# A change to a kernel

A Trainium2 kernel in raw Bass. Each change is traced through the code before it is run; then its result is given, and at the end why.

## The inputs

From the reference program:

~~~python
kernel_name = 'mk_hybrid_d2_jaxref_r8_c460b9'
~~~

The reference program's inputs, by name, type and shape:

~~~text
L0_attn_a_x: float32 [1, 2048, 256]
L0_attn_a_Wq: float32 [256, 256]
L0_attn_a_Wk: float32 [256, 256]
L0_attn_a_Wv: float32 [256, 256]
L0_attn_a_Wo: float32 [256, 256]
L0_attn_b_Wq: float32 [256, 256]
L0_attn_b_Wk: float32 [256, 256]
L0_attn_b_Wv: float32 [256, 256]
L0_attn_b_Wo: float32 [256, 256]
L0_ffn_w_gate: float32 [1024, 256]
L0_ffn_w_up: float32 [1024, 256]
L0_ffn_w_down: float32 [256, 1024]
L1_attn_a_W_attn: float32 [256, 768]
L1_attn_a_W_proj: float32 [256, 256]
L1_attn_a_lambda_q1: float32 [256]
L1_attn_a_lambda_k1: float32 [256]
L1_attn_a_lambda_q2: float32 [256]
L1_attn_a_lambda_k2: float32 [256]
L1_attn_b_Wkv: float32 [256, 64]
L1_attn_b_Wkup: float32 [64, 256]
L1_attn_b_Wvup: float32 [64, 256]
L1_attn_b_Wq: float32 [256, 256]
L1_attn_b_Wqr: float32 [256, 64]
L1_attn_b_Wkr: float32 [64, 64]
L1_attn_b_Wo: float32 [256, 256]
L1_ffn_weight: float32 [256, 256]
L1_ffn_scale: float32 [256]
~~~

## The kernel

This version passes the check below. Parts that the changes do not touch are left out, as marked.

~~~python
from contextlib import ExitStack
import numpy as np
import concourse.bass as bass
from concourse import mybir
F32 = mybir.dt.float32
F32R = mybir.dt.float32r
BF16 = mybir.dt.bfloat16
I32 = mybir.dt.int32
ALU = mybir.AluOpType
ACT = mybir.ActivationFunctionType
AX = mybir.AxisListType
P = 128
T, D, HID = 2048, 256, 1024
H, DH = 16, 16
NB = T // P
CH = 512
NC = T // CH
BPC = CH // P
KD = D // P
# ... lines 20 to 26 left out
ROPE = 64
LATENT = 64
LN_EPS = 1e-5
EPS = 1e-7
LOWEST = -3.0e38
# ... lines 32 to 48 left out
    def next(self):
        self.k += 1
        return self.base + self.k
class Layer:
    def __init__(self, name, causal, zeros, rope, sem):
        self.name, self.causal, self.zeros, self.rope = name, causal, zeros, rope
# ... lines 55 to 77 left out
        self.pieces = []
# ... lines 79 to 87 left out
        self.slot_free = [s(f"slot_free{i}") for i in range(SLOTS)]
# ... lines 89 to 102 left out
        for step in self.steps:
# ... lines 104 to 111 left out
        steps, left = self.steps[:at + 1] + [("hand",)], list(pieces)
        for step in self.steps[at + 1:]:
# ... lines 114 to 120 left out
        self.steps = steps
        self.pieces = [x for x in pieces if x]
    def diagonal(self, u):
        _, c, sb, off = self.units[u]
        return self.causal and sb >= BPC * c
    def plan(self):
        width = lambda u: (CH - self.units[u][3]) / CH
        ones, done_at, turned = [], [], None
        values = [] if self.causal else [(0.0, ("val", n, i)) for n in range(NB // 2) for i in range(2)]
# ... lines 130 to 143 left out
        done_at.append(sum(x[0] for x in ones))
# ... lines 145 to 159 left out
        whole = run
# ... lines 161 to 171 left out
        steps, late, run, given, at = [], [], 0.0, 0.0, 0
        rests = list(REST_ORDER) if self.zeros else []
        for cost, step in twos:
# ... lines 175 to 194 left out
            if step[0] == "pv" and step[1] in self.chunk_last:
                assert not late
                cell = self.chunk_last.index(step[1])
                steps.append(("save", cell))
# ... lines 199 to 212 stand in the diff
    ctx = ExitStack()
    with ctx:
# ... lines 215 to 223 left out
        HT = sb("HT", [P, NC, KD, CH])
        ON = HT[:].rearrange("p c k t -> p (c k t)").rearrange("p (b d) -> p b d", d=D)
        VO = sb("VO", [P, NB * H * VW + 2 * DH - VW])
        VALL = VO[:, 0:NB * H * VW].rearrange("p (b h d) -> p b h d", h=H, d=VW)
        VALUES = VALL[:, :, :, 0:DH]
# ... lines 229 to 231 left out
        QF = sb_at("QF", [P, 2 * NP * T], F32, q_at)
        k_at = next_offset()
        KR = sb("KR", [P, 2 * NP * T], F32R)
        KF = sb_at("KF", [P, 2 * NP * T], F32, k_at)
        PF = sb("PF", [P, SETS * HG * CH])
        PT = PF[:].rearrange("p (u j t) -> p u j t", u=SETS, j=HG)
        wa_at = next_offset()
        WA = sb("WA", [P, 6144])
# ... lines 240 to 243 left out
        WC = sb("WC", [P, 3072])
# ... lines 245 to 262 left out
        NW = sb("NW", [P, 8, BPC])
        LAM = sb("LAM", [P, 8])
        QSC = sb("QSC", [P, 1])
        SEL = sb("SEL", [P, 2])
        PS = ctx.enter_context(nc.psum_tensor("PS", [P, 8 * CH], F32))
        bank = lambda b, n=CH, o=0: PS[:, b * CH + o:b * CH + o + n]
# ... lines 269 to 273 left out
        Y2_LOW = QF[:, 3072:4096].rearrange("p (b d) -> p b d", d=D)
        TH = PF[:, 0:1024].rearrange("p (x t) -> p x t", x=2)
        TA = PF[:, 1024:2048].rearrange("p (x t) -> p x t", x=2)
        Y2 = PF[:, 2048:3072].rearrange("p (b d) -> p b d", d=D)
        CUM = PF[:, 2048:4096].rearrange("p (x k t) -> p x k t", x=2, k=KD)
        CKV = PF[0:LATENT, 3072:4096].rearrange("p (x t) -> p x t", x=2)
        VH = PF[:, 4096:5120].rearrange("p (k t) -> p k t", k=KD)
        VS = PF[:, 5120:6144].rearrange("p (x t) -> p x t", x=2)
        STG = [PF[:, o:o + 2 * CH].rearrange("p (i t) -> p i t", i=2) for o in (4096, 5120, 2048, 3072)]
# ... lines 283 to 288 left out
        COS = KF[0:ROPE, 4096:4096 + T]
        SIN = KF[0:ROPE, 4096 + T:4096 + 2 * T]
        RA = WA[0:ROPE, 5120:6144].rearrange("p (x t) -> p x t", x=2)
# ... lines 292 to 299 left out
        W2 = {"q": sq(WC, 0), "o": sq(WC, 512)}
        WN = sq(WC, 1024)
        SCALE = WC[:, 1536:1792]
        WKV = WC[:, 1792:1920].rearrange("p (k n) -> p k n", k=KD)
        WQR = [WC[:, 1920 + 128 * i:2048 + 128 * i].rearrange("p (k n) -> p k n", k=KD) for i in range(2)]
        WKR = [WC[0:LATENT, 2176 + 64 * i:2240 + 64 * i] for i in range(2)]
        WKUP = WC[0:LATENT, 2304:2560]
        WVUP = WC[0:LATENT, 2560:2816]
# ... lines 308 to 327 left out
        rope_tab_in = sem("rope_tab_in")
        const_ready = sem("const_ready")
        gp = sem("gp")
        d_ready, d_free = sem("d_ready"), sem("d_free")
        a_ready, a_free = sem("a_ready"), sem("a_free")
# ... lines 333 to 335 left out
        high_ready = sem("high_ready")
        rope_ready = sem("rope_ready")
        rope_split = sem("rope_split")
# ... lines 339 to 341 left out
        parts_out = [sem(f"parts_out{i}") for i in range(len(STG))]
        k_in = [sem(f"b_k_in{c}") for c in range(NC)]
        q_in = [sem(f"b_q_in{c}") for c in range(NC)]
        n2_ready, n2_tanh = sem("n2_ready"), sem("n2_tanh")
        lam_dots, lam_exp, lam_done = sem("lam_dots"), sem("lam_exp"), sem("lam_done")
# ... lines 347 to 349 left out
        vc = sem("vc")
# ... lines 351 to 359 left out
        HAS_NORM = {"in", "o0", "ffn", "lin", "o1", "hyp", "o2"}
        def with_norms(steps):
            found, pending = [], None
            for k, c in steps:
                found.append((k, c))
                if pending is not None:
                    found.append(("nt", pending))
# ... lines 367 to 381 stand in the diff
        N_TRANSPOSED = 16
# ... lines 383 to 410 stand in the diff
                    use(A_AT, a_used, 4 + len(A_AT) % 4)
# ... lines 412 to 424 stand in the diff
        STACK_DMAS = 16 * 12
        ROW_DMAS = 16 * 8
        ROPE_DMAS = 16 * 8
        PARTS_ORDER = {"p0": [("q", 0), ("q", 1), ("k", 0), ("k", 1)], "p1": [("k", 0), ("q", 0), ("k", 1), ("q", 1)]}
        PARTS_ORDER["p2"] = PARTS_ORDER["p0"]
        STACK_IN = {"a": NC, "b": 0, "c": NC}
        part_at, part_uses = [], [0] * len(STG)
# ... lines 432 to 437 left out
        passed = {n: sem(f"passed_{n}") for n in ("sp", "pool", "dve")}
# ... lines 439 to 441 left out
        def _(sp):
# ... lines 443 to 461 left out
            def stored(n):
                i, uses = part_at[n]
                sp.wait_ge(parts_out[i], 16 * (uses + 1))
            def project_b(c, d0):
                t = slice(c * CH, (c + 1) * CH)
                for i, (w, e) in enumerate(PARTS_ORDER["p1"]):
                    n = parts.next() - 1
                    parts_b[c, w, e] = n
                    sp.wait_ge(d_free, d0 + i + 1)
# ... lines 471 to 475 left out
                if c < NC - 1:
                    load_b("k", c)
            def load_b(w, c):
# ... lines 479 to 485 stand in the diff
                if L.rope:
                    tiles += [(scr_r[w][:, :, t], ROPE) for w in "qk"]
                for i, (dst, rows) in enumerate(tiles):
                    if i == 0 and c > 0:
# ... lines 490 to 496 stand in the diff
                    if (kind, c, i) == ("p0", 1, 0):
                        sp.wait_ge(a_free, wt_done)
                        sp.wait_ge(const_ready, N_CONST)
                    if c > 0:
                        load_chunk(L, c - 1, range(3 * i // len(tiles), 3 * (i + 1) // len(tiles)))
                        if L.rope and i < 4:
                            load_rope(L, c - 1, range(i, i + 1))
                parts_at[L.name, c] = parts.k
# ... lines 505 to 534 left out
            def attention_steps(L):
# ... lines 536 to 543 left out
                for at, step in enumerate(L.steps):
# ... lines 545 to 547 left out
                    if L.rope and step[0] == "max" and L.jobs[step[1]][1] == NP - 1:
                        n = step[1] // NP + AR_RING
                        if len(L.tiles) <= n < n_tiles:
                            for slot, uses in L.taken[at]:
                                sp.wait_ge(L.slot_free[slot], uses)
# ... lines 553 to 556 left out
                    if step[0] == "rope":
                        n = step[1]
# ... lines 559 to 565 stand in the diff
                        if i == 0:
                            if g > 1:
                                sp.wait_ge(L.pv_done, (g - 1) * L.n_group)
                            elif L.zeros:
                                for n in REST_ORDER:
                                    slot, uses = L.slot_at["rest", n][0]
                                    sp.wait_ge(L.slot_free[slot], uses)
# ... lines 573 to 606 left out
            for kind, steps in PROGRAM:
                if steps is None:
                    attention(att[kind])
                    if kind == "A":
# ... lines 611 to 616 left out
                        for i in range(2):
                            for h in range(2):
                                o = half * (h if i == 0 else 1 - h)
                                dst = slice(o, o + half)
                                src = slice(half * h, half * (h + 1))
# ... lines 622 to 640 stand in the diff
        def _(pool):
            g_ = nc.gpsimd
            order = Count()
            def link(ins):
                ins.then_inc(gp, 1)
                pool.wait_ge(gp, order.next())
# ... lines 647 to 676 left out
            def attention_steps(L):
                for step in L.steps:
# ... lines 679 to 692 left out
                    if step[0] == "score" and L.diagonal(step[1]):
                        _, u, q = step
# ... lines 695 to 700 left out
            for kind, steps in PROGRAM:
                if steps is None:
                    L = att[kind]
                    if L.zeros:
                        suffixes()
                        pool.sem_inc(L.rest_used, 2)
# ... lines 707 to 713 stand in the diff
                        for n, w in enumerate(("q", "k")):
                            for i in range(2):
                                dst = W1A[w].rearrange("p k (h i d) -> p k h i d", i=2, d=DH // 2)[:, :, :, i, :]
                                o = (2 * i + n) * half
                                src = WAT[:, :, o:o + half].rearrange("p k (h d) -> p k h d", d=DH // 2)
                                for kk in range(KD):
                                    g_.tensor_copy(dst[:, kk], src[:, kk]).then_inc(perm_done, 1)
        @block.tensor
        def _(pe):
            mm = nc.tensor.matmul
            nd, na = Count(), Count()
            def d_bank():
# ... lines 726 to 731 stand in the diff
                if before:
                    pe.wait_ge(a_free, before)
                return b
            def over_k(dst, left, right, n=KD):
                for k in range(n):
                    ins = mm(dst, left(k), right(k), start=k == 0, stop=k == n - 1)
                return ins
# ... lines 739 to 742 left out
            def weight_transposes():
# ... lines 744 to 751 left out
                for m in range(0, HID // P, 2):
# ... lines 753 to 755 left out
                    ins.then_inc(a_ready, 1)
                for w in ("q", "k", "v", "o"):
                    b = a_bank()
                    for i in range(4):
# ... lines 760 to 766 stand in the diff
                    if j == 0:
                        norm_of[c] = norms.next() - 1
                        pe.wait_ge(norm_ready, norms.k)
                    b = a_bank()
                    for i in range(BPC):
# ... lines 772 to 783 stand in the diff
                    half_rows(j - KD, lambda kk, i: x[:, kk, blk(i)], lambda kk: OUTW[k][:, kk, :], KD, d_bank, d_ready)
                if k in ("hyp", "hypout") and j < KD:
# ... lines 786 to 791 stand in the diff
            def half_rows(h, left, right, n_k, ring, ready):
                b = ring()
                for i in range(2):
                    ins = over_k(bank(b, D, i * D), lambda k: left(k, 2 * h + i), right, n_k)
                ins.then_inc(ready, 1)
            def main(k, c, d0, a0):
                if k == "wt":
# ... lines 799 to 808 stand in the diff
                pe.wait_ge(a_free, HT_AT[norm_of[c]])
                if k in ("p0", "p1"):
                    L, W, _ = PROJ[k]
# ... lines 812 to 815 left out
                    for w, e in PARTS_ORDER[k]:
                        b = d_bank()
# ... lines 818 to 842 stand in the diff
                            b = d_bank()
                            over_k(bank(b), lambda kk: W[:, kk, m * P:(m + 1) * P], ht).then_inc(d_ready, 1)
                    for h in range(BPC // 2):
                        b = d_bank()
                        for i in range(2):
                            for m in range(HID // P):
                                if h == 0 and i == 0:
                                    pe.wait_ge(d_free, d0 + 2 * m + 2)
# ... lines 851 to 878 left out
            def attention(L):
# ... lines 880 to 882 left out
                for at, step in enumerate(L.steps):
# ... lines 884 to 964 left out
                    if step[0] == "pv":
                        u = step[1]
                        g, c, sb_, off = L.units[u]
                        first, last = u in L.chunk_first, u in L.chunk_last
                        if first and u > 0:
                            pe.wait_ge(L.out_saved, g * NC + c)
# ... lines 971 to 974 left out
                        for j in range(HG):
                            ins = mm(PS[32 * j:32 * j + 2 * DH, 7 * CH + off:8 * CH], v_tile(sb_, HG * g + j), PT[:, u % SETS, j, off:CH],
# ... lines 977 to 991 stand in the diff
            sc = nc.scalar
            na, nd = Count(), Count()
            c_tanh, c_v, c_n2 = Count(), Count(), Count()
            def take(dst, src_of, scale=1.0, rows=P):
                n = na.next() - 1
                act.wait_ge(a_ready, n + 1)
                src = src_of(A_AT[n][0])
# ... lines 999 to 1004 stand in the diff
                        for m in range(2):
                            take(w[:, k, m * CH:(m + 1) * CH], bank).then_inc(a_free, 1)
                for m in range(4):
                    take(WDT[:, 2 * m:2 * m + 2, :], lambda b: bank(b).rearrange("p (m d) -> p m d", d=D)).then_inc(a_free, 1)
                for w in ("q", "k", "v", "o"):
                    take(WL[w], lambda b: bank(b).rearrange("p (k e) -> p k e", k=KD)).then_inc(a_free, 1)
            def main(k, c, d0, a0):
                if k == "wt":
                    weight_copies()
                if k == "lin":
                    for e in range(KD):
                        n = c_v.next()
# ... lines 1017 to 1054 stand in the diff
                        act.wait_ge(d_ready, d0 + 2 * m + 1)
                        if n > 2:
# ... lines 1057 to 1067 stand in the diff
                    take(HT[:, c, j, :], bank).then_inc(a_free, 1)
            parts, rope_parts = Count(), Count()
            gates = []
            for kind, steps in PROGRAM:
                if steps is None:
                    L = att[kind]
                    act.sem_inc(L.out_read, 1)
                    for step in L.steps:
# ... lines 1076 to 1093 left out
                        if step[0] == "rest":
                            slot, uses = L.slot_at[step][0]
# ... lines 1096 to 1099 left out
                        if step[0] == "val" and step[2] == 1:
                            b0 = 2 * step[1]
                            take(VALUES[:, b0:b0 + 2].rearrange("p b h d -> p (b h) d"),
                                 lambda b: bank(b).rearrange("p (x d) -> p x d", d=DH)).then_inc(a_free, 1)
                        if step[0] == "piece":
                            piece(*step[1:], low=True)
                        if step[0] == "save":
                            cell = step[1]
                            act.wait_ge(L.pv_done, L.chunk_last[cell] + 1)
# ... lines 1109 to 1116 stand in the diff
            order = Count()
            nd = Count()
            c_tanh, c_parts, c_n2, c_ropes = Count(), Count(), Count(), Count()
# ... lines 1120 to 1124 left out
            def bank_in():
                n = nd.next() - 1
                dve.wait_ge(d_ready, n + 1)
                return D_AT[n][0]
# ... lines 1129 to 1136 left out
            def norm(c):
                n = norms.next() - 1
                link(*[v.bn_stats(ST[:, i, :], X[:, BPC * c + i, :]) for i in range(BPC)])
                link(*[v.bn_aggr(MV[:, i, :], ST[:, i, :]) for i in range(BPC)])
                link(v.tensor_scalar(NW[:, 0, :], MV[:, :, 1], LN_EPS, None, ALU.add))
                rsqrt(NW[:, 1, :], NW[:, 0, :], NW[:, 2, :])
                if n >= 2:
                    dve.wait_ge(a_free, HT_AT[n - 2])
                for i in range(BPC):
                    ins = v.tensor_scalar(lnh(n)[:, i, :], X[:, BPC * c + i, :], MV[:, i, 0:1], NW[:, 1, i:i + 1],
                                          ALU.subtract, ALU.mult)
                ins.then_inc(norm_ready, 1)
            def residual(c, halves=range(2)):
                for h in halves:
# ... lines 1151 to 1153 left out
                    ins.then_inc(d_free, 1)
                    order_x(ins)
            def order_x(ins):
                dve.wait_ge(d_free, nd.k)
            def low_part(rows, n, src, factor):
                dve.wait_ge(high_ready, n + 1)
                stg = STG[part_at[n][0]]
# ... lines 1161 to 1192 stand in the diff
                        bg = bank_in()
                        dve.wait_ge(tanh_ready, n)
                        v.scalar_tensor_tensor(out=TA[:, n % 2, :], in0=TH[:, n % 2, :], scalar=1.0, in1=bank(bg),
                                               op0=ALU.add, op1=ALU.mult).then_inc(d_free, 1)
                        dve.wait_ge(d_free, nd.k)
                        bu = bank_in()
                        v.scalar_tensor_tensor(out=GT[:, m, :], in0=TA[:, n % 2, :], scalar=0.5, in1=bank(bu),
                                               op0=ALU.mult, op1=ALU.mult).then_inc(d_free, 1)
                    residual(c)
                if k == "lin":
                    for e in range(KD):
# ... lines 1204 to 1214 left out
                        ins = v.scalar_tensor_tensor(out=VH[:, e, :], in0=bank(b), scalar=float(D) ** 0.5 / T, in1=CUM[:, c % 2, e, :],
                                                     op0=ALU.mult, op1=ALU.mult)
                        ins.then_inc(d_free, 1)
# ... lines 1218 to 1239 stand in the diff
                    link(v.tensor_tensor(NW[:, 3, :], NW[:, 0, :], NW[:, 1, :], ALU.mult))
                    v.tensor_scalar(NW[:, 4, :], NW[:, 3, :], EPS, None, ALU.max).then_inc(n2_ready, 1)
# ... lines 1242 to 1248 stand in the diff
                    link(v.tensor_scalar(NW[:, 7, :], NW[:, 7, :], EPS, None, ALU.max))
                    link(v.reciprocal(NW[:, 7, :], NW[:, 7, :]))
                    link(v.tensor_scalar(NW[:, 7, :], NW[:, 7, :], MAX_NORM, 1.0, ALU.mult, ALU.min))
                    link(v.tensor_tensor(NW[:, 7, :], NW[:, 7, :], NW[:, 6, :], ALU.mult))
                    done = []
                    for i in range(BPC):
                        x = X[:, BPC * c + i, :]
                        done.append(v.scalar_tensor_tensor(out=x, in0=y2[:, i, :], scalar=NW[:, 7, i:i + 1], in1=x,
                                                           op0=ALU.mult, op1=ALU.add))
                    if k == "hypout":
                        done[-1].then_inc(x_done, 1)
# ... lines 1260 to 1266 stand in the diff
                found = {}
                def clink(ins):
                    ins.then_inc(L.chain, 1)
                    dve.wait_ge(L.chain, chain.next())
                for at, step in enumerate(L.steps):
                    if step[0] in ("mtr", "otr", "rope"):
                        slot, uses = L.slot_at[step][0]
                        dve.wait_ge(L.slot_ready[slot], uses)
# ... lines 1275 to 1363 left out
            def attention(L):
# ... lines 1365 to 1368 left out
                if L.rope:
                    dve.wait_ge(a_free, A_COUNT[L_KEY[L.name]])
                attention_steps(L)
            for kind, steps in PROGRAM:
                if steps is None:
                    if kind == "A":
                        dve.wait_ge(const_ready, N_CONST)
# ... lines 1376 to 1388 stand in the diff
          "L0b_q": "L0_attn_b_Wq", "L0b_k": "L0_attn_b_Wk", "L0b_v": "L0_attn_b_Wv", "L0b_o": "L0_attn_b_Wo",
          "gate": "L0_ffn_w_gate", "up": "L0_ffn_w_up", "down": "L0_ffn_w_down", "attn": "L1_attn_a_W_attn",
# ... lines 1391 to 1411 left out
~~~

## The check

Each version is built for the chip and then run in the instruction-level simulator with its race detector on. The run must end, and the outputs must be finite and agree with the reference within bounds. A version can fail by a data race, a semaphore race, a deadlock, NaN or inf, wrong values, a read of memory that it has not written, or a refusal by the build. The simulator fills memory that was never written with NaN and refuses most reads of bytes that still belong to an earlier tile. The race detector takes semaphore waits and drains, with what follows from them, as order. Queue order serves between TensorE's matmuls and transposes, except in the row-tile case below; on another engine it does not order a compute instruction's write after an earlier compute instruction's read, whatever the distance. It also counts as data races, when nothing orders them, two engines on one PSUM bank and 32-partition quadrant, reads included; two matmuls from different row tiles of one tiling mode into one bank and quadrant; and two Pool instructions in which different Q7 cores both read or both write the same 16 partitions, the cores being counted from each operand's start partition. A wait on an engine's compute instruction covers its earlier compute instructions. Most reads of SBUF or PSUM bytes last written under another tensor's name are refused, padding included.

## Change 1, to the kernel above

~~~diff
--- before.py
+++ after.py
@@ -199,14 +199,36 @@
                 late.append((run + 3.0, ("otr", cell)))
         steps += [x for _, x in ones[at:]]
         self.steps = steps + [x for _, x in late]
-N_PARTS = {"o0": 4, "o1": 4, "o2": 4, "hyp": 3, "hypout": 3, "nt": 2}
+_T, _M, _R, _V = (0, 1), (1, 0), (2, 0), (0, 2)
+PARTS = {"nt": [_T, _T], "p2": [(1, 1), _M, _M, _M, _R, _R, _V]}
+PARTS.update({k: [_T, _T, _M, _M, (0, 0)] for k in ("o0", "o1", "o2")})
+PARTS.update({"hyp": [_M, _M, (0, 0), (0, 0), (0, 0)], "hypout": [_M, _M, (0, 0), (0, 0)]})
 def tail_pieces(o, last, more):
-    whole = lambda k, c, n: [(k, c, j) for j in range(n)]
-    out = lambda c: [(o, c, 0), (o, c, 1), (o, c, 2), None, (o, c, 3), None]
-    hyp = lambda c: [(last, c, 0), None, (last, c, 1), None]
-    return out(0) + out(1) + whole("nt", 0, 2) + hyp(0) + out(2) + [(last, 0, 2)] + whole("nt", 1, 2) + more
-TAIL = {"b": tail_pieces("o1", "hyp", []),
-        "c": tail_pieces("o2", "hypout", [("hypout", 1, 0), None, ("hypout", 1, 1), ("nt", 2, 0), ("nt", 2, 1), ("hypout", 1, 2)])}
+    out = lambda c: [(o, c, 0), (o, c, 1), (o, c, 2), None, (o, c, 3), (o, c, 4)]
+    turn = lambda c: [("nt", c, 0), ("nt", c, 1)]
+    hyp = lambda c: [(last, c, 0), None, (last, c, 1), (last, c, 2)]
+    found = out(0) + out(1) + turn(0) + hyp(0) + out(2) + turn(1)
+    if more:
+        found += hyp(1) + [(last, 0, 3)] + turn(2) + hyp(2) + [(last, 1, 3)]
+    return found
+TAIL = {"b": tail_pieces("o1", "hyp", False), "c": tail_pieces("o2", "hypout", True)}
+def among(steps, others):
+    found = []
+    for x in steps:
+        found.append(x)
+        if others:
+            found.append(others.pop(0))
+    return found + others
+def openings():
+    found = [("hyp", 0, 3), ("hyp", 0, 4), ("nt", 2), ("o1", 3, 0), ("o1", 3, 1), ("o1", 3, 2), ("o1", 3, 3), ("nt", 0)]
+    for c in range(NC):
+        p = [("p2", c, j) for j in range(len(PARTS["p2"]))]
+        h = [("hyp", c + 1, j) for j in range(5)] + [("nt", c + 1)] if c + 1 < NC else []
+        if c == 0:
+            h[2:2] = [("o1", 3, 4)]
+            h[4:4] = [("nt", 3)]
+        found += among(p, h)
+    return found
 TAKES = {"max": 2, "mtr": 1, "otr": 1, "rope": 1, "rest": 1}
 def build(nc, a, out):
     nc.disable_value_cache = True
@@ -367,15 +389,16 @@
                 pending = c if k in HAS_NORM else None
             assert pending is None
             return found
-        after_b = [("nt", 2), ("o1", 3), ("nt", 0), ("hyp", 1), ("p2", 0), ("nt", 3), ("hyp", 2), ("nt", 1), ("p2", 1), ("hyp", 3),
-                   ("nt", 2), ("p2", 2), ("nt", 3), ("p2", 3)]
-        after_c = [("o2", 3), ("hypout", 2), ("nt", 3), ("hypout", 3)]
+        def in_parts(steps):
+            return [y for x in steps for y in ([x] if len(x) == 3 or x[0] not in PARTS else [x + (j,) for j in range(len(PARTS[x[0]]))])]
+        after_b = in_parts(openings())
+        after_c = in_parts([("hypout", 2, 3), ("o2", 3), ("nt", 3), ("hypout", 3)])
         start = wave("in", "p0")
         start.insert(start.index(("p0", 0)) + 1, ("wt", 0))
         start.append(("rest", 0))
         middle = wave("o0", "ffn", "lin", "ffn")
         middle = middle[:-1] + [("p1", 0), ("p1", 1)] + middle[-1:] + [("p1", 2), ("p1", 3)] + each("v1")
-        PROGRAM = [("in", with_norms(start)), ("A", None), ("", with_norms(middle)), ("B", None),
+        PROGRAM = [("in", in_parts(with_norms(start))), ("A", None), ("", in_parts(with_norms(middle))), ("B", None),
                    ("", after_b), ("C", None), ("", after_c)]
         OUTW = {"o0": W0["o"], "o1": W1A["o"], "o2": W2["o"], "lin": WL["o"]}
         PROJ = {"p0": (L0, W0, T ** -0.5), "p1": (L1, W1A, None), "p2": (L2, W2, (DH + ROPE) ** -0.5)}
@@ -383,28 +406,32 @@
         TAIL_D, TAIL_A = (0, 1), 2
         BANKS = {"in": (0, 0), "wt": (0, N_TRANSPOSED), "rest": (0, 0), "p0": (4, 2), "p1": (4, 0), "v1": (0, 2), "p2": (8, 3), "o0": (2, 2), "o1": (2, 2), "o2": (2, 2),
                  "ffn": (18, 0), "lin": (6, 2), "hyp": (2, 0), "hypout": (2, 0)}
-        BANKS["nt"] = (0, KD)
         D_COUNT, A_COUNT, D_LAST, HT_AT = {}, {}, {}, []
         D_AT, A_AT, d_used, a_used, NORM_LOW = [], [], {}, {}, []
         def use(at, used, b):
             at.append((b, used.get(b, 0)))
             used[b] = len(at)
+        PART_D = {}
+        def turned_or_normed(k, j, low):
+            if k == "nt" and j == KD - 1:
+                HT_AT.append(len(A_AT))
+            if k in HAS_NORM and j in (None, 4):
+                NORM_LOW.append(low)
         for kind, steps in PROGRAM:
             if steps is None:
                 D_COUNT[kind], A_COUNT[kind], D_LAST[kind] = len(D_AT), len(A_AT), dict(d_used)
                 for k, c, j in att[kind].pieces:
-                    if k == "nt" or k in ("o1", "o2") and j < KD:
+                    d_banks, a_banks = PARTS[k][j]
+                    for _ in range(d_banks):
+                        use(D_AT, d_used, TAIL_D[len(D_AT) % 2])
+                    for _ in range(a_banks):
                         use(A_AT, a_used, TAIL_A)
-                    elif (k, j) not in (("hyp", 2), ("hypout", 2)):
-                        use(D_AT, d_used, TAIL_D[len(D_AT) % 2])
-                    if k == "nt" and j == KD - 1:
-                        HT_AT.append(len(A_AT))
-                    if k in HAS_NORM and j == N_PARTS[k] - 1:
-                        NORM_LOW.append(True)
+                    turned_or_normed(k, j, True)
                 continue
-            for i, (k, c) in enumerate(steps):
-                steps[i] = (k, c, len(D_AT), len(A_AT))
-                d_banks, a_banks = BANKS[k]
+            for i, (k, c, *j) in enumerate(steps):
+                d0, a0 = len(D_AT), len(A_AT)
+                steps[i] = (k, c, *j, d0, a0)
+                d_banks, a_banks = PARTS[k][j[0]] if j else BANKS[k]
                 for _ in range(d_banks):
                     use(D_AT, d_used, len(D_AT) % 4)
                 for _ in range(a_banks):
@@ -412,13 +439,14 @@
                 if k == "wt":
                     wt_done = len(A_AT)
                 if k == "rest":
-                    rest_a0 = steps[i][3]
+                    rest_a0 = a0
                 if (k, c) == ("v1", 0):
-                    v1_a0 = steps[i][3]
-                if k == "nt":
-                    HT_AT.append(len(A_AT))
-                if k in HAS_NORM:
-                    NORM_LOW.append(False)
+                    v1_a0 = a0
+                if k in ("p0", "p1"):
+                    PART_D[k, c] = [d0 + n for n in range(4)]
+                if k == "p2":
+                    PART_D.setdefault((k, c), []).extend(range(d0, len(D_AT)))
+                turned_or_normed(k, j[0] if j else None, False)
         lnh = lambda n: (LNH_LOW if NORM_LOW[n] else LNH)[:, n % 2]
         L_KEY = {"a": "A", "b": "B", "c": "C"}
         block = ctx.enter_context(nc.Block())
@@ -479,7 +507,7 @@
                 stored(parts_b[c, w, 0])
                 load_stacks(L1, 0, 0, slice(c * CH, (c + 1) * CH), range(3), (w,), {"q": q_in, "k": k_in}[w][c])
             parts_b = {}
-            def project(kind, c, d0):
+            def project(kind, c):
                 L = PROJ[kind][0]
                 t = slice(c * CH, (c + 1) * CH)
                 tiles = [(scr[L.name, w][:, e * P:(e + 1) * P, t], P) for w, e in PARTS_ORDER[kind]]
@@ -490,7 +518,7 @@
                         parts_in_dram(L, c - 1)
                     n = parts.next() - 1
                     if rows == P:
-                        sp.wait_ge(d_free, d0 + i + 1)
+                        sp.wait_ge(d_free, PART_D[kind, c][i] + 1)
                     else:
                         sp.wait_ge(rope_split, rope_parts.next())
                     store(n, dst, rows)
@@ -559,7 +587,7 @@
                         tb, i, s0, w = L.tiles[n]
                         sp.wait_ge(ar_made, n + 1)
                         sp.dma_start(scr_ar[tb, :, s0:s0 + w], AR[n % AR_RING][:, 0:w]).then_inc(ar_out[n % AR_RING], 16)
-                    if step[0] == "piece" and step[1:] == ("hypout", step[2], 2):
+                    if step[0] == "piece" and step[1:] == ("hypout", step[2], 3):
                         write_out(step[2])
                     if step[0] == "pv" and step[1] in stacks:
                         g, i = stacks[step[1]]
@@ -622,19 +650,19 @@
                                 sp.dma_start(WQR[i][:, :, dst], km(a["qr"])[:, :, src]).then_inc(w2_in, 16)
                                 sp.dma_start(WKR[i][:, dst], a["kr"][:, src]).then_inc(w2_in, 16)
                     continue
-                for k, c, d0, a0 in steps:
+                for k, c, *j, d0, a0 in steps:
                     if (k, c) == ("p1", 0):
                         sp.wait_ge(l1w_free, 1)
                         sp.dma_start(WAT, km(a["attn"])).then_inc(w1_in, 16)
-                    if (k, c) == ("p2", 0):
+                    if (k, c, *j) == ("p2", 0, 0):
                         sp.wait_ge(L1.pv_done, L1.n_unit)
                         sp.dma_start(COS, a["cos"]).then_inc(rope_tab_in, 16)
                         sp.dma_start(SIN, a["sin"]).then_inc(rope_tab_in, 16)
                     if k == "p1":
                         project_b(c, d0)
-                    elif k in PROJ:
-                        project(k, c, d0)
-                    if k == "hypout":
+                    elif k in PROJ and j in ([], [0]):
+                        project(k, c)
+                    if k == "hypout" and j == [3]:
                         write_out(c)
             sp.wait_ge(out_dma, 16 * NC)
         @block.gpsimd
@@ -707,7 +735,7 @@
                         pool.sem_inc(L.rest_ready, 4)
                     attention_steps(L)
                     continue
-                for k, c, d0, a0 in steps:
+                for k, c, *j, d0, a0 in steps:
                     if (k, c) == ("p1", 0):
                         pool.wait_ge(w1_in, 16)
                         half = D // 2
@@ -726,6 +754,8 @@
                 b, before = D_AT[nd.next() - 1]
                 if before:
                     pe.wait_ge(d_free, before)
+                if b in held:
+                    pe.wait_ge(*held.pop(b))
                 return b
             def a_bank():
                 b, before = A_AT[na.next() - 1]
@@ -760,7 +790,7 @@
                         ins = nc.tensor.transpose(bank(b, P, i * P), NATL[w][:, i % 2, (i // 2) * P:(i // 2 + 1) * P], IDF[:])
                     ins.then_inc(a_ready, 1)
             norms = Count()
-            norm_of, turned_at = {}, {}
+            norm_of, turned_at, latent_at, held = {}, {}, {}, {}
             def piece(k, c, j, low=False):
                 blk = lambda i: slice(i * P, (i + 1) * P)
                 if k == "nt":
@@ -772,12 +802,15 @@
                         ins = nc.tensor.transpose(bank(b, P, i * P), lnh(norm_of[c])[:, i, j * P:(j + 1) * P], IDF[:])
                     ins.then_inc(a_ready, 1)
                 if k in ("o0", "o1", "o2") and j < KD:
+                    if (j, c) == (0, NC - 1):
+                        for x in sorted(held):
+                            pe.wait_ge(*held.pop(x))
                     b = a_bank()
                     for i in range(BPC):
                         ins = nc.tensor.transpose(bank(b, P, i * P), ON[:, BPC * c + i, j * P:(j + 1) * P], IDF[:])
                     ins.then_inc(a_ready, 1)
                     turned_at[c] = na.k
-                if k in ("o0", "o1", "o2") and j >= KD:
+                if k in ("o0", "o1", "o2") and KD <= j < 2 * KD:
                     if j == KD:
                         pe.wait_ge(a_free, turned_at[c])
                     x = OT_LOW if low else OT[:, c % 2]
@@ -786,6 +819,32 @@
                     if j == 0:
                         pe.wait_ge(a_free, HT_AT[norm_of[c]])
                     half_rows(j, lambda kk, i: HT[:, c, kk, blk(i)], lambda kk: WN[:, kk, :], KD, d_bank, d_ready)
+                if k == "p2":
+                    W = W2
+                    ht = lambda kk: HT[:, c, kk, :]
+                    if j == 0:
+                        pe.wait_ge(a_free, HT_AT[norm_of[c]])
+                        b = a_bank()
+                        over_k(bank(b)[0:LATENT], lambda kk: WKV[:, kk, :], ht).then_inc(a_ready, 1)
+                        latent_at[c] = na.k
+                    if j < 2:
+                        b = d_bank()
+                        over_k(bank(b), lambda kk: W["q"][:, kk, j * P:(j + 1) * P], ht).then_inc(d_ready, 1)
+                    if j == 2:
+                        pe.wait_ge(a_free, latent_at[c])
+                    if j in (2, 3):
+                        b, e = d_bank(), j - 2
+                        mm(bank(b), WKUP[:, e * P:(e + 1) * P], CKV[:, c % 2, :], start=True, stop=True).then_inc(d_ready, 1)
+                    if j == 4:
+                        for i in range(2):
+                            b = d_bank()
+                            over_k(bank(b)[0:ROPE], lambda kk: WQR[i][:, kk, :], ht).then_inc(d_ready, 1)
+                    if j == 5:
+                        for i in range(2):
+                            b = d_bank()
+                            mm(bank(b)[0:ROPE], WKR[i], CKV[:, c % 2, :], start=True, stop=True).then_inc(d_ready, 1)
+                    if j == 6:
+                        token_major(lambda kk, i: CKV[:, c % 2, blk(i)], lambda kk: WVUP, 1, a_bank, a_ready)
             def token_major(left, right, n_k, ring, ready, wide=2):
                 for h in range(BPC // 2):
                     half_rows(h, left, right, n_k, ring, ready)
@@ -799,10 +858,6 @@
                     weight_transposes()
                     return
                 if k in ("rest", "v1", "in"):
-                    return
-                if k in N_PARTS:
-                    for j in range(N_PARTS[k]):
-                        piece(k, c, j)
                     return
                 ht = lambda kk: HT[:, c, kk, :]
                 blk = lambda i: slice(i * P, (i + 1) * P)
@@ -818,25 +873,6 @@
                         over_k(bank(b), lambda kk: W[w][:, kk, e * P:(e + 1) * P], ht).then_inc(d_ready, 1)
                     if k == "p0":
                         token_major(lambda kk, i: HT[:, c, kk, blk(i)], lambda kk: W["v"][:, kk, :], KD, a_bank, a_ready)
-                if k == "p2":
-                    L, W, _ = PROJ[k]
-                    b = a_bank()
-                    over_k(bank(b)[0:LATENT], lambda kk: WKV[:, kk, :], ht).then_inc(a_ready, 1)
-                    latent_done = na.k
-                    for e in range(KD):
-                        b = d_bank()
-                        over_k(bank(b), lambda kk: W["q"][:, kk, e * P:(e + 1) * P], ht).then_inc(d_ready, 1)
-                    pe.wait_ge(a_free, latent_done)
-                    for e in range(KD):
-                        b = d_bank()
-                        mm(bank(b), WKUP[:, e * P:(e + 1) * P], CKV[:, c % 2, :], start=True, stop=True).then_inc(d_ready, 1)
-                    for i in range(2):
-                        b = d_bank()
-                        over_k(bank(b)[0:ROPE], lambda kk: WQR[i][:, kk, :], ht).then_inc(d_ready, 1)
-                    for i in range(2):
-                        b = d_bank()
-                        mm(bank(b)[0:ROPE], WKR[i], CKV[:, c % 2, :], start=True, stop=True).then_inc(d_ready, 1)
-                    token_major(lambda kk, i: CKV[:, c % 2, blk(i)], lambda kk: WVUP, 1, a_bank, a_ready)
                 if k == "ffn":
                     for m in range(HID // P):
                         for W in (WGT, WUT):
@@ -977,15 +1013,21 @@
                                      start=first, stop=last, tile_position=(0, 32 * j), skip_group_check=True)
                         ins.then_inc(L.pv_done, 1)
                 for slot, uses in L.taken[-1]:
-                    pe.wait_ge(L.slot_free[slot], uses)
+                    if L.pieces:
+                        held[slot] = (L.slot_free[slot], uses)
+                    else:
+                        pe.wait_ge(L.slot_free[slot], uses)
                 pe.wait_ge(L.out_saved, NG * NC)
             pe.wait_ge(const_ready, 1)
             for kind, steps in PROGRAM:
                 if steps is None:
                     attention(att[kind])
                     continue
-                for k, c, d0, a0 in steps:
-                    main(k, c, d0, a0)
+                for k, c, *j, d0, a0 in steps:
+                    if j:
+                        piece(k, c, *j)
+                    else:
+                        main(k, c, d0, a0)
             assert (nd.k, na.k) == (len(D_AT), len(A_AT))
         @block.scalar
         def _(act):
@@ -999,6 +1041,11 @@
                 if scale == 1.0:
                     return sc.copy(dst, src)
                 return sc.mul(dst, src, scale)
+            def value_copies(c):
+                for h in range(2):
+                    b0 = BPC * c + 2 * h
+                    take(VALUES[:, b0:b0 + 2].rearrange("p b h d -> p (b h) d"),
+                         lambda b: bank(b).rearrange("p (x d) -> p x d", d=DH)).then_inc(a_free, 1)
             def weight_copies():
                 for w in (WGT, WUT):
                     for k in range(KD):
@@ -1017,38 +1064,16 @@
                         if n > 2:
                             act.wait_ge(v_used, n - 2)
                         take(VS[:, n % 2, :], bank).then_inc(a_free, 1)
-                if k in N_PARTS:
-                    for j in range(N_PARTS[k]):
-                        piece(k, c, j)
-                if k == "p2":
-                    take(CKV[:, c % 2, :], lambda b: bank(b)[0:LATENT]).then_inc(a_free, 1)
                 if k == "rest":
                     act.wait_ge(lam_dots, 1)
                     sc.activation(LAM[:, 2:4], LAM[:, 4:6], ACT.Exp).then_inc(lam_exp, 1)
-                if k in ("p0", "p1", "p2"):
-                    L, W, scale = PROJ[k]
-                    for i, (w, e) in enumerate(PARTS_ORDER[k]):
-                        if (w, scale, c, e) == ("q", None, 0, 0):
-                            act.wait_ge(lam_done, 1)
-                        factor = 1.0 if w == "k" else QSC[:] if scale is None else float(scale)
-                        x, uses = part_at[parts.next() - 1]
-                        if uses:
-                            act.wait_ge(parts_out[x], 16 * uses)
-                        act.wait_ge(d_ready, d0 + i + 1)
-                        sc.activation(STG[x][:, 0, :].bitcast(F32R), bank(D_AT[d0 + i][0]), ACT.Copy, scale=factor).then_inc(high_ready, 1)
-                    if L.rope:
-                        for _ in "qk":
-                            n = parts.next() - 1
-                            x, uses = part_at[n]
-                            act.wait_ge(parts_out[x], 16 * uses)
-                            act.wait_ge(rope_ready, rope_parts.next())
-                            sc.copy(STG[x][0:ROPE, 0, :].bitcast(F32R), TH[0:ROPE, n % 2, :]).then_inc(high_ready, 1)
+                if k in ("p0", "p1"):
+                    for i in range(4):
+                        high_part(k, c, i)
                     if (k, c) == ("p0", 0):
                         act.wait_ge(const_ready, N_CONST)
-                    for h in range(0 if k == "p1" else 2):
-                        b0 = BPC * c + 2 * h
-                        take(VALUES[:, b0:b0 + 2].rearrange("p b h d -> p (b h) d"),
-                             lambda b: bank(b).rearrange("p (x d) -> p x d", d=DH)).then_inc(a_free, 1)
+                    if k == "p0":
+                        value_copies(c)
                 if k == "ffn":
                     for m in range(HID // P):
                         n = c_tanh.next()
@@ -1057,11 +1082,36 @@
                             act.wait_ge(d_free, gates[n - 3])
                         gates.append(d0 + 2 * m + 1)
                         sc.activation(TH[:, n % 2, :], bank(D_AT[d0 + 2 * m][0]), ACT.Tanh, scale=0.5).then_inc(tanh_ready, 1)
+            def high_part(k, c, i):
+                L, W, scale = PROJ[k]
+                w, e = PARTS_ORDER[k][i]
+                if (w, scale, c, e) == ("q", None, 0, 0):
+                    act.wait_ge(lam_done, 1)
+                factor = 1.0 if w == "k" else QSC[:] if scale is None else float(scale)
+                stg = staging()
+                n = PART_D[k, c][i]
+                act.wait_ge(d_ready, n + 1)
+                sc.activation(stg[:, 0, :].bitcast(F32R), bank(D_AT[n][0]), ACT.Copy, scale=factor).then_inc(high_ready, 1)
+            def staging():
+                x, uses = part_at[parts.next() - 1]
+                if uses:
+                    act.wait_ge(parts_out[x], 16 * uses)
+                return STG[x]
             def piece(k, c, j, low=False):
+                if k == "p2" and j == 0:
+                    take(CKV[:, c % 2, :], lambda b: bank(b)[0:LATENT]).then_inc(a_free, 1)
+                if k == "p2" and j < 4:
+                    high_part(k, c, j)
+                if k == "p2" and j in (4, 5):
+                    stg = staging()
+                    act.wait_ge(rope_ready, rope_parts.next())
+                    sc.copy(stg[0:ROPE, 0, :].bitcast(F32R), TH[0:ROPE, j % 2, :]).then_inc(high_ready, 1)
+                if k == "p2" and j == 6:
+                    value_copies(c)
                 if k in ("o0", "o1", "o2") and j < KD:
                     x = OT_LOW if low else OT[:, c % 2]
                     take(x[:, j, :], bank, 1.0 - LAMBDA_INIT if k == "o1" else 1.0).then_inc(a_free, 1)
-                if k in ("hyp", "hypout") and j == N_PARTS[k] - 1:
+                if k in ("hyp", "hypout") and j == 3:
                     act.wait_ge(n2_ready, c_n2.next())
                     sc.activation(NW[:, 5, :], NW[:, 4, :], ACT.Tanh).then_inc(n2_tanh, 1)
                 if k == "nt":
@@ -1109,8 +1159,11 @@
                             act.wait_ge(L.out_read, cell + 1)
                             sc.copy(OS[:], bank(7)).then_inc(L.out_saved, 1)
                     continue
-                for k, c, d0, a0 in steps:
-                    main(k, c, d0, a0)
+                for k, c, *j, d0, a0 in steps:
+                    if j:
+                        piece(k, c, *j)
+                    else:
+                        main(k, c, d0, a0)
         @block.vector
         def _(dve):
             v = nc.vector
@@ -1161,32 +1214,9 @@
                 return v.scalar_tensor_tensor(out=stg[0:rows, 1, :].bitcast(F32R), in0=src, scalar=factor,
                                               in1=stg[0:rows, 0, :], op0=ALU.mult, op1=ALU.subtract)
             def main(k, c, d0, a0):
-                if k in PROJ:
-                    L, W, scale = PROJ[k]
-                    for w, e in PARTS_ORDER[k]:
-                        b = bank_in()
-                        factor = 1.0 if w == "k" else QSC[:] if scale is None else float(scale)
-                        low_part(P, c_parts.next() - 1, bank(b), factor).then_inc(d_free, 1)
-                    if L.rope:
-                        if c == 0:
-                            dve.wait_ge(rope_tab_in, 32)
-                        t = slice(c * CH, (c + 1) * CH)
-                        for w in "qk":
-                            s = float(scale) if w == "q" else 1.0
-                            n = c_parts.next() - 1
-                            for i, tab in enumerate((COS, SIN)):
-                                b = bank_in()
-                                v.scalar_tensor_tensor(out=RA[:, i, :], in0=bank(b)[0:ROPE], scalar=s, in1=tab[:, t],
-                                                       op0=ALU.mult, op1=ALU.mult).then_inc(d_free, 1)
-                            dve.wait_ge(d_free, nd.k)
-                            if c_ropes.k >= 2:
-                                dve.wait_ge(rope_split, c_ropes.k - 1)
-                            v.tensor_tensor(TH[0:ROPE, n % 2, :], RA[:, 0, :], RA[:, 1, :], ALU.add).then_inc(rope_ready, 1)
-                            low_part(ROPE, n, TH[0:ROPE, n % 2, :], 1.0).then_inc(rope_split, 1)
-                            dve.wait_ge(rope_split, c_ropes.next())
-                if k in N_PARTS:
-                    for j in range(N_PARTS[k]):
-                        piece(k, c, j)
+                if k in ("p0", "p1"):
+                    for i in range(4):
+                        next_low(k, i)
                 if k == "ffn":
                     for m in range(HID // P):
                         n = c_tanh.next()
@@ -1218,22 +1248,49 @@
                     residual(c)
                     if c == NC - 1:
                         v.tensor_copy(NW[:, 6, 0:1], ONE[:]).then_inc(l1w_free, 1)
+            y2_at = {}
+            tail_y2 = {x[:2] for t in TAIL.values() for x in t if x and x[0] in ("hyp", "hypout")}
+            def next_low(k, i):
+                w, e = PARTS_ORDER[k][i]
+                scale = PROJ[k][2]
+                b = bank_in()
+                factor = 1.0 if w == "k" else QSC[:] if scale is None else float(scale)
+                low_part(P, c_parts.next() - 1, bank(b), factor).then_inc(d_free, 1)
             def piece(k, c, j, low=False):
-                if k in ("o0", "o1", "o2") and j >= KD:
+                if k == "p2" and j < 4:
+                    next_low(k, j)
+                if k == "p2" and j in (4, 5):
+                    if (c, j) == (0, 4):
+                        dve.wait_ge(rope_tab_in, 32)
+                    t = slice(c * CH, (c + 1) * CH)
+                    s = float(PROJ[k][2]) if j == 4 else 1.0
+                    n = c_parts.next() - 1
+                    for i, tab in enumerate((COS, SIN)):
+                        b = bank_in()
+                        v.scalar_tensor_tensor(out=RA[:, i, :], in0=bank(b)[0:ROPE], scalar=s, in1=tab[:, t],
+                                               op0=ALU.mult, op1=ALU.mult).then_inc(d_free, 1)
+                    dve.wait_ge(d_free, nd.k)
+                    if c_ropes.k >= 2:
+                        dve.wait_ge(rope_split, c_ropes.k - 1)
+                    v.tensor_tensor(TH[0:ROPE, j % 2, :], RA[:, 0, :], RA[:, 1, :], ALU.add).then_inc(rope_ready, 1)
+                    low_part(ROPE, n, TH[0:ROPE, j % 2, :], 1.0).then_inc(rope_split, 1)
+                    dve.wait_ge(rope_split, c_ropes.next())
+                if k in ("o0", "o1", "o2") and KD <= j < 2 * KD:
                     residual(c, (j - KD,))
-                    if j == N_PARTS[k] - 1:
-                        norm(c)
-                if k not in ("hyp", "hypout"):
+                if k in HAS_NORM and j == 4:
+                    norm(c)
+                if k not in ("hyp", "hypout") or j == 4:
                     return
-                y2 = Y2_LOW if low else Y2
+                y2 = Y2_LOW if (k, c) in tail_y2 else Y2
                 if j < 2:
                     if (k, c, j) == ("hyp", 0, 0):
                         dve.wait_ge(w2_in, 16 * 15)
                     b = bank_in()
                     v.tensor_tensor(y2[:, 2 * j:2 * j + 2, :], bank(b).rearrange("p (b d) -> p b d", d=D),
                                     SCALE.unsqueeze(1).to_broadcast([P, 2, D]), ALU.mult).then_inc(d_free, 1)
-                if j == 1:
-                    dve.wait_ge(d_free, nd.k)
+                    y2_at[c] = nd.k
+                if j == 2:
+                    dve.wait_ge(d_free, y2_at[c])
                     link(*[v.tensor_tensor_reduce(out=JUNK[:, i * D:(i + 1) * D], in0=y2[:, i, :], in1=y2[:, i, :], scale=1.0, scalar=0.0,
                                                   op0=ALU.mult, op1=ALU.add, accum_out=NW[:, 0, i:i + 1]) for i in range(BPC)])
                     rsqrt(NW[:, 1, :], NW[:, 0, :], NW[:, 2, :])
@@ -1242,7 +1299,7 @@
                     dve.wait_ge(n2_ready, c_n2.next())
                     link(v.tensor_scalar(NW[:, 6, :], NW[:, 4, :], EPS, None, ALU.add))
                     link(v.reciprocal(NW[:, 6, :], NW[:, 6, :]))
-                if j == 2:
+                if j == 3:
                     dve.wait_ge(n2_tanh, c_n2.k)
                     link(v.tensor_tensor(NW[:, 6, :], NW[:, 5, :], NW[:, 6, :], ALU.mult))
                     link(v.tensor_tensor(NW[:, 7, :], NW[:, 3, :], NW[:, 6, :], ALU.mult))
@@ -1260,7 +1317,6 @@
                         dve.wait_ge(x_done, c + 1)
                     else:
                         link(*done)
-                        norm(c)
             def attention_steps(L):
                 chain = Count()
                 junk = [None, None]
@@ -1376,13 +1432,15 @@
                         lambdas()
                     attention(att[kind])
                     continue
-                for k, c, d0, a0 in steps:
+                for k, c, *j, d0, a0 in steps:
                     if k == "in":
                         dve.wait_ge(x_ins[c], 16)
                         norm(c)
+                    elif j:
+                        piece(k, c, *j)
                     else:
                         main(k, c, d0, a0)
-                        if k in ("ffn", "lin"):
+                        if k in HAS_NORM:
                             norm(c)
     return nc
 _NAMES = {"x": "L0_attn_a_x", "L0a_q": "L0_attn_a_Wq", "L0a_k": "L0_attn_a_Wk", "L0a_v": "L0_attn_a_Wv", "L0a_o": "L0_attn_a_Wo",
~~~

### Trace

1. Hunks in order.
   - Tables: `N_PARTS` becomes `PARTS`. `tail_pieces` is rewritten with hyp split into matmul (0, 1), norm factor (2), update (3) and norm (4). `among` and `openings` are new.
   - Program and bank tables: `in_parts`, `PART_D`, `turned_or_normed`; touches `D_AT`, `A_AT`, `HT_AT`, `NORM_LOW`.
   - SP: the store wait goes through `PART_D`; `write_out` moves to part 3.
   - Pool: unpacking only.
   - PE: p2 moves into `piece`; `held` defers the end-of-attention slot waits.
   - ACT: `high_part`, `staging`, p2 pieces; the tanh moves to j == 3.
   - DVE: `next_low`, rope pieces, `y2_at`; `y2` is chosen by `tail_y2`; `norm` moves to j == 4.

2. Bank counts. For o1, [_T,_T,_M,_M,(0,0)] gives two A banks and two D banks, as before. hyp has two D banks. p2 sums to D: 1+1+1+1+2+2 = 8 and A: 1+2 = 3, equal to the old (8, 3). PE piece p2 takes an A bank and a D bank at j=0, one D at j=1, 2 and 3, two at j=4 and 5, and two A at j=6 through `token_major`. The final PE assert is consistent.

3. Norm numbering in phase b. The tail makes norms 0, 1, 2 (o1 chunks 0 to 2) and turns 0 and 1. `openings` then runs hyp 0 j=4 (norm 3), nt 2 (index 2), o1 3 j=0..3, nt 0 (index 3). For c = 0, h becomes hyp1.0, hyp1.1, o1 3.4 (norm 4), hyp1.2, nt 3 (index 4), hyp1.3, hyp1.4 (norm 5), nt 1 (index 5). PE's `norms.next() - 1` meets the DVE's order each time. Norm 4 waits `HT_AT[2]`, which is nt 2, earlier on PE and ACT. This closes.

4. p2 interleaved with hyp. CKV of chunk c is taken by ACT at j=0, and PE waits `latent_at[c]` at j == 2. `PART_D` for p2 lists the eight D indices in order, and SP uses the first four. Rope scratch is `TH[..., j % 2]`; its reuse by the next chunk is two ropes later, and `dve.wait_ge(rope_split, c_ropes.next())` covers the earlier halves. NW rows 0 to 2 are used by norm 4 between hyp1.1 and hyp1.2, but rows 3 to 7 are not, so norm 4 leaves hyp's factors alone. Whether p2's staging buffers avoid `Y2` at PF 2048 rests on lines left out.

5. `held`. Does an A bank get used before the deferred wait? `d_bank` pops a held entry; `a_bank` does not. The flush stands at `if (j, c) == (0, NC - 1)` in an o piece. In phase c the first PE work is o2 3 j=0, so it is flushed. In phase b, `("nt", 2)` takes two A banks in 4..7 before `("o1", 3, 0)`. If a held slot is one of those banks, its last reader is unordered. Which slots `L.taken[-1]` holds is left out, so this stays open.

6. Tail of phase c by hand. `tail_pieces("o2", "hypout", True)` gives out(0), out(1), turn(0), hyp(0), out(2), turn(1), then `hyp(1) + [(last, 0, 3)] + turn(2) + hyp(2) + [(last, 1, 3)]`. So chunk 1's parts 0, 1 and 2 precede chunk 0's part 3. Do the buffers between part 2 and part 3 survive that? `tail_y2` holds ("hypout", 0), (…, 1) and (…, 2), so `y2 = Y2_LOW if (k, c) in tail_y2 else Y2` gives one `Y2_LOW` for all three. It is QF columns 3072..4095, 1024 columns, which is 4 blocks of 256: exactly one chunk, no double buffer. Chunk 1's parts 0 and 1 overwrite chunk 0's y2 before chunk 0's part 3 reads it in `in0=y2[:, i, :]`. Rows 3, 4 and 6 of NW are single as well.

7. The semaphores there. Let n2_ready and n2_tanh stand at b before hyp(0). DVE part 2 of chunk 0 writes NW[:, 4] with `.then_inc(n2_ready, 1)`, giving b+1. Part 2 of chunk 1 writes NW[:, 4] again, giving b+2. ACT does nothing for hypout parts 0 to 2. At chunk 0's part 3 it runs `act.wait_ge(n2_ready, c_n2.next())` with b+1, then reads NW[:, 4] into NW[:, 5].
   The wait at b+1 is met by the first write alone. DVE does not wait on n2_tanh between the two part 2s: its only such wait is in part 3, `dve.wait_ge(n2_tanh, c_n2.k)`. So the second DVE write of NW[:, 4] and the ACT read have no printed order in either direction. With the old sequence, part 2 (the tanh and update) of chunk 0 came before the next chunk's write, and that wait ordered it.

8. Could attention steps supply an order from DVE to ACT? The two pieces are adjacent in the list without even a None. They follow out(2), so the remaining units appear to belong to the last chunk of the last head group, where the printed ACT and PE waits on attention results (slots, `pv_done`, `out_read`) do not mention n2. Even an edge from DVE to ACT would only make ACT read chunk 1's factor. Placement lines 104 to 111 and 114 to 120 and the ACT steps 1076 to 1093 are left out, so an incidental edge cannot be wholly excluded. ACT can arrive early, having no work in parts 0 to 2, which makes the overlap real.

9. Does DVE hang? At chunk 0's part 3, `c_n2.k` is b+2, while ACT has signalled only b+1. ACT reaches b+2 at `("hypout", 1, 3)`. Between them come turn(2), which needs norm 2 (already done in out(2) j=4), and hyp(2), whose two D banks 0 and 1 were freed by chunk 1's parts 0 and 1. Nothing printed there needs DVE, so ACT can go on and DVE is released. Chunk 1's part 3 then waits b+3, signalled by `("hypout", 2, 3)` in after_c, where ACT waits n2_ready b+3, already given. A hang would need an attention step depending on DVE in that stretch, which the printed lines do not show.

10. Values, if nothing stopped the run: x of chunk 0 gets chunk 1's y2 with chunk 1's factors, and chunk 1 gets chunk 2's. That is certain from the order in step 6, finite, and wrong, but it shows only when outputs are compared.

11. Weighing. The phase c tail is broken. The first symptom met is the unordered pair on NW[:, 4]: ACT's tanh read for chunk 0 against DVE's rewrite for chunk 1. A race detector reports it during the run, before any comparison of outputs. Step 5 adds a possible PSUM race in the same class, earlier. Wrong values rank second, and a hang third. The forecast is a data race.

Verdict before the run: it fails with a data race (chance of passing: 4 in 100).

### Result

The version failed with a data race.

~~~text
RaceCondition: Single-core race (core 0)
WRITE(NW) without proper synchronization with prior op READ(NW) which is Activation instruction #1484, but this WRITE is only synchronized with Activation instructions through #1482.
Prior Instruction I-22009 : ACT Activation wait:S[n2_ready]>=5 out=[dt.float32@NW_set+20:[[32, 128], [1, 4]]] in=[dt.float32@NW_set+16:[[32, 128], [1, 4]], 0, 1, 0] func=ActivationFunctionType.Tanh  update:S[n2_tanh]++1
Current Instruction I-31016 : DVE TensorScalarPtr wait:S[vc]>=776 out=[dt.float32@NW_set+16:[[32, 128], [1, 4]]] in=[dt.float32@NW_set+12:[[32, 128], [1, 4]], 0.0000001] op0=AluOpType.max reverse0=False op1=AluOpType.bypass reverse1=False apply_transpose=False is_tensor_scalar_addr=False is_scalar_tensor_tensor=False is_tensor_tensor_scan=False negate_second_output=False  update:S[n2_ready]++1
~~~

## Trying a fix

Steps 6 and 7 found this fault: Activation #1484, waiting `n2_ready` >= 5 (b is 4), reads NW columns 16 to 19, row 4, for chunk 0; the DVE `max` rewrites them for chunk 1. The repair must put each part 3 before the next chunk's part 0, which also saves the single `Y2_LOW`.

~~~diff
--- before.py
+++ after.py
@@ -210,5 +210,5 @@
     found = out(0) + out(1) + turn(0) + hyp(0) + out(2) + turn(1)
     if more:
-        found += hyp(1) + [(last, 0, 3)] + turn(2) + hyp(2) + [(last, 1, 3)]
+        found += [(last, 0, 3)] + hyp(1) + turn(2) + [(last, 1, 3)] + hyp(2)
     return found
 TAIL = {"b": tail_pieces("o1", "hyp", False), "c": tail_pieces("o2", "hypout", True)}
~~~

Part 3 makes the DVE wait for `n2_tanh`, so the next rewrite of NW row 4 follows the tanh read, and `Y2_LOW` is consumed before it is refilled. Chunk 2 stays pending alone until `("hypout", 2, 3)`. Part 3 takes no bank and the list keeps its length, so the bank tables hold. The remaining risk is a fault after this point, such as the last `Y2_LOW` read beside `o2` chunk 3 buffers; the same pattern in phase b raised no report. Chance of passing: 86 in 100.

The patched version passed the check.

The pass confirms the new order in the simulator; the patched version was not run on a chip. The patch cures the fault; the split and `held` stay. The try says each part 3 "must" precede the next part 0. `NW` row 4 alone needs it before the next part 2; `Y2_LOW` needs the earlier place. With the single buffers kept, the order is what has to change; separate buffers for each pending chunk were not tried.

## Why change 1 failed

The deciding rule is that a write after another engine's read needs a wait that follows the read. It comes from the check's message, and the Trainium skill's architecture page calls unsynced concurrent access to one memory a real hazard. Before the change, each chunk's last part held both the tanh and its wait and ran before the next chunk's write. A chip would be harmed: by DVE's own code order, chunk 0 would be updated from chunk 1's y2 (not run).

The trace in hindsight. The forecast was right, and step 7 decided it with the exact pair. The failure shows that no incidental edge ordered that pair, which step 8 had left open. Steps 4, 5, 8 and 9 lean on left-out lines or on a guess about where the attention steps fall. The patched version keeps the `held` code of step 5 and the p2 pieces of step 4 and passes, so neither gave a fault in the simulator. It no longer has step 6's overwrite of `Y2_LOW` or step 10's wrong values; the failing run stopped before its outputs were compared. Step 9's absence of a hang in the failing order was not run through.

To carry over. When a stage is split into parts and parts of neighbouring chunks are interleaved, list every single-buffered value that lives between the parts, and check that every reader still comes before the next chunk's write in the code, and that a wait, or whatever else counts as order between the two, puts the write after it. `NW` row 4 has a reader on another engine; `Y2_LOW` is read and rewritten by the DVE alone, and there the code order itself was wrong.
